# Result stores of the second pass moved from the SP queue to the GpSimd queue, in a raw-semaphore GNN kernel

A Trainium2 kernel in raw Bass, reviewed for correctness before it was run.

## The reference

~~~python
import numpy as np
import jax
import jax.numpy as jnp
def _softmax(x, axis=-1):
    return jax.nn.softmax(x, axis=axis)
def _gelu(x):
    return jax.nn.gelu(x, approximate=True)
def _silu(x):
    return jax.nn.silu(x)
def _sigmoid(x):
    return jax.nn.sigmoid(x)
def _layernorm(x, axis=-1, eps=1e-05):
    m = jnp.mean(x, axis=axis, keepdims=True)
    v = jnp.var(x, axis=axis, keepdims=True)
    return (x - m) / jnp.sqrt(v + eps)
def _scatter_add(tgt, idx, src, axis=0):
    return tgt.at[idx].add(src)
def _segment_sum(src, seg, n):
    return jax.ops.segment_sum(src, seg, n)
kernel_name = 'mk_adj_resnorm_d2_adj_r2_a3da42'
def setup_inputs(seed: int=0):
    np.random.seed(seed)
    _w = jnp.asarray
    def _rec_inputs():
        import jax
        import jax.numpy as jnp
        _gk = jax.random.key(seed)
        x = -9.806e-05 + 1 * jax.random.normal(jax.random.fold_in(_gk, 1), (4096, 64), jnp.float32)
        _a = jax.random.bernoulli(jax.random.fold_in(_gk, 2), 0.00390625, (4096, 4096))
        _a = jnp.logical_or(_a, jnp.swapaxes(_a, -1, -2))
        _a = jnp.logical_or(_a, jnp.eye(4096, dtype=bool))
        _af = _a.astype(jnp.float32)
        _af = _af * jax.random.uniform(jax.random.fold_in(_gk, 3), (4096, 4096), jnp.float32, 0.05, 5.41998)
        adj = _af
        return (x, adj)
    x, adj = _rec_inputs()
    def _L0_gnn_setup():
        import jax, jax.numpy as jnp
        import numpy as np
        N = 4096
        H = 64
        ALPHA = 0.2
        NEG_INF = -9000000000000000.0
        def gru_cell(x, h, w_ih, w_hh, b_ih, b_hh):
            gi = x @ w_ih.T + b_ih
            gh = h @ w_hh.T + b_hh
            ir, iz, inn = jnp.split(gi, 3, axis=1)
            hr, hz, hn = jnp.split(gh, 3, axis=1)
            r = jax.nn.sigmoid(ir + hr)
            z = jax.nn.sigmoid(iz + hz)
            n = jnp.tanh(inn + r * hn)
            return (1.0 - z) * n + z * h
        def gat(h, node_adj, edge_adj, W, a):
            hw = h @ W
            h_plus = (node_adj > 0).astype(hw.dtype) @ hw
            h_minus = (node_adj < 0).astype(hw.dtype) @ hw
            e_plus = jax.nn.leaky_relu(jnp.concatenate([h_plus, h_minus], axis=1) @ a, ALPHA)
            e_minus = jax.nn.leaky_relu(jnp.concatenate([h_minus, h_plus], axis=1) @ a, ALPHA)
            att = jnp.where(edge_adj > 0, e_plus, NEG_INF)
            att = jnp.where(edge_adj < 0, e_minus, att)
            att = jax.nn.softmax(att, axis=1)
            return att * edge_adj @ hw
        key = jax.random.key(seed)
        ks = jax.random.split(key, 12)
        f32 = jnp.float32
        inp = {'h': jax.random.normal(ks[0], (N, H), f32), 'node_adj': jax.random.normal(ks[1], (N, N), f32), 'edge_adj': jax.random.normal(ks[2], (N, N), f32), 'W_gat': jax.random.normal(ks[3], (H, H), f32) * (1.414 * np.sqrt(6.0 / (2 * H))), 'a_gat': jax.random.normal(ks[4], (2 * H, 1), f32) * (1.414 * np.sqrt(6.0 / (2 * H + 1))), 'w_ih_e': jax.random.normal(ks[5], (3 * H, 2 * H), f32) * 0.01, 'w_hh_e': jax.random.normal(ks[6], (3 * H, H), f32) * 0.01, 'b_ih_e': jnp.zeros((3 * H,), f32), 'b_hh_e': jnp.zeros((3 * H,), f32), 'w_ih_n': jax.random.normal(ks[7], (3 * H, H), f32) * 0.01, 'w_hh_n': jax.random.normal(ks[8], (3 * H, H), f32) * 0.01, 'b_ih_n': jnp.zeros((3 * H,), f32), 'b_hh_n': jnp.zeros((3 * H,), f32)}
        return inp
    _L0_gnn_all = _L0_gnn_setup()
    _L0_gnn_in = {k: v for k, v in _L0_gnn_all.items() if k in ('W_gat', 'a_gat', 'w_ih_e', 'w_hh_e', 'b_ih_e', 'b_hh_e', 'w_ih_n', 'w_hh_n', 'b_ih_n', 'b_hh_n')}
    del _L0_gnn_all
    def _L1_gnn_setup():
        import jax, jax.numpy as jnp
        import numpy as np
        N = 5000
        DIM = 64
        F_CONST = 1.0
        B_CONST = 0.1
        R_CONST = 0.01
        key = jax.random.key(seed)
        k1, k2 = jax.random.split(key)
        t = jnp.zeros((1,), dtype=jnp.float32)
        x = jax.random.uniform(k1, (N, DIM), dtype=jnp.float32)
        A = jax.random.uniform(k2, (N, N), dtype=jnp.float32)
        return {'t': t, 'x': x, 'A': A}
    _L1_gnn_all = _L1_gnn_setup()
    _L1_gnn_in = {k: v for k, v in _L1_gnn_all.items() if k in ('t',)}
    del _L1_gnn_all
    return {'x': x, 'adj': adj, 'L0_gnn_W_gat': _L0_gnn_in['W_gat'], 'L0_gnn_a_gat': _L0_gnn_in['a_gat'], 'L0_gnn_w_ih_e': _L0_gnn_in['w_ih_e'], 'L0_gnn_w_hh_e': _L0_gnn_in['w_hh_e'], 'L0_gnn_b_ih_e': _L0_gnn_in['b_ih_e'], 'L0_gnn_b_hh_e': _L0_gnn_in['b_hh_e'], 'L0_gnn_w_ih_n': _L0_gnn_in['w_ih_n'], 'L0_gnn_w_hh_n': _L0_gnn_in['w_hh_n'], 'L0_gnn_b_ih_n': _L0_gnn_in['b_ih_n'], 'L0_gnn_b_hh_n': _L0_gnn_in['b_hh_n'], 'L1_gnn_t': _L1_gnn_in['t']}
def reference(x, adj, L0_gnn_W_gat, L0_gnn_a_gat, L0_gnn_w_ih_e, L0_gnn_w_hh_e, L0_gnn_b_ih_e, L0_gnn_b_hh_e, L0_gnn_w_ih_n, L0_gnn_w_hh_n, L0_gnn_b_ih_n, L0_gnn_b_hh_n, L1_gnn_t):
    import jax
    import jax.numpy as jnp
    def _L0_gnn_ref(h, node_adj, edge_adj, W_gat, a_gat, w_ih_e, w_hh_e, b_ih_e, b_hh_e, w_ih_n, w_hh_n, b_ih_n, b_hh_n):
        import jax, jax.numpy as jnp
        import numpy as np
        N = 4096
        H = 64
        ALPHA = 0.2
        NEG_INF = -9000000000000000.0
        def gru_cell(x, h, w_ih, w_hh, b_ih, b_hh):
            gi = x @ w_ih.T + b_ih
            gh = h @ w_hh.T + b_hh
            ir, iz, inn = jnp.split(gi, 3, axis=1)
            hr, hz, hn = jnp.split(gh, 3, axis=1)
            r = jax.nn.sigmoid(ir + hr)
            z = jax.nn.sigmoid(iz + hz)
            n = jnp.tanh(inn + r * hn)
            return (1.0 - z) * n + z * h
        def gat(h, node_adj, edge_adj, W, a):
            hw = h @ W
            h_plus = (node_adj > 0).astype(hw.dtype) @ hw
            h_minus = (node_adj < 0).astype(hw.dtype) @ hw
            e_plus = jax.nn.leaky_relu(jnp.concatenate([h_plus, h_minus], axis=1) @ a, ALPHA)
            e_minus = jax.nn.leaky_relu(jnp.concatenate([h_minus, h_plus], axis=1) @ a, ALPHA)
            att = jnp.where(edge_adj > 0, e_plus, NEG_INF)
            att = jnp.where(edge_adj < 0, e_minus, att)
            att = jax.nn.softmax(att, axis=1)
            return att * edge_adj @ hw
        d_node = jnp.diag(node_adj)
        d_edge = jnp.diag(edge_adj)
        A_node = node_adj - jnp.diag(d_node)
        A_edge = edge_adj - jnp.diag(d_edge)
        node_support = jnp.concatenate([(A_node > 0).astype(h.dtype) @ h, (A_node < 0).astype(h.dtype) @ h], axis=1)
        edge_output = gru_cell(node_support, h, w_ih_e, w_hh_e, b_ih_e, b_hh_e)
        edge_support = gat(h, A_node, A_edge, W_gat, a_gat)
        node_output = gru_cell(edge_support, h, w_ih_n, w_hh_n, b_ih_n, b_hh_n)
        return d_edge[:, None] * edge_output + d_node[:, None] * node_output
    def _L1_gnn_ref(t, x, A):
        import jax, jax.numpy as jnp
        import numpy as np
        N = 5000
        DIM = 64
        F_CONST = 1.0
        B_CONST = 0.1
        R_CONST = 0.01
        Ax = A @ x
        outer = R_CONST * jnp.sum(x * Ax, axis=1, keepdims=True)
        return F_CONST - B_CONST * x - outer
    x = _layernorm(x + _L0_gnn_ref(x, adj, adj, L0_gnn_W_gat, L0_gnn_a_gat, L0_gnn_w_ih_e, L0_gnn_w_hh_e, L0_gnn_b_ih_e, L0_gnn_b_hh_e, L0_gnn_w_ih_n, L0_gnn_w_hh_n, L0_gnn_b_ih_n, L0_gnn_b_hh_n), axis=-1)
    x = _layernorm(x + _L1_gnn_ref(L1_gnn_t, x, adj), axis=-1)
    return x
_drawn_inputs = setup_inputs
def setup_inputs(seed=0):
    import zlib
    import numpy as np
    out = dict(_drawn_inputs(seed))
    spreads = {'L0_gnn_b_ih_e': (0.0, 0.1),
     'L0_gnn_b_hh_e': (0.0, 0.339),
     'L0_gnn_b_ih_n': (0.0, 0.1),
     'L0_gnn_b_hh_n': (0.0, 0.326)}
    factors = {'L0_gnn_w_hh_e': 3.096, 'L0_gnn_w_hh_n': 3.092}
    for name, (base, spread) in spreads.items():
        noise = np.random.default_rng([zlib.crc32(name.encode()), seed]).standard_normal(out[name].shape)
        drawn = base * np.exp(spread * noise) if base else spread * noise
        out[name] = jnp.asarray(drawn.astype(out[name].dtype))
    for name, factor in factors.items():
        out[name] = (out[name] * factor).astype(out[name].dtype)
    return out
~~~

## The kernel before

This version deadlocked:

~~~text
DeadlockException: Deadlock detected!
simulate(): machine quiescent with 58 timeline(s) still parked — deadlock:
  core 0 I-1356: parked on SemWait { wait: SyncWait { sync_type: semaphore, id: 132, ant_name: Some("s_var"), wait_mode: sem_ge_imm, wait_value: Some(12), wait_reg: None }, receive_overhead_ns: 35 }
  core 0 I-1358: parked on DeviceAcquire { device: Engine { engine: Pool, component: WAIT_STAGE }, role: OTHER, parts: DeviceParts { mask: 65535, mode: 0 } }
  core 0 I-1360: parked on DeviceAcquire { device: Engine { engine: Pool, component: WAIT_STAGE }, role: OTHER, parts: DeviceParts { mask: 65535, mode: 0 } }
  core 0 I-1362: parked on DeviceAcquire { device: Engine { engine: Pool, component: WAIT_STAGE }, role: OTHER, parts: DeviceParts { mask: 65535, mode: 0 } }
  core 0 I-1364: parked on DeviceAcquire { device: Engine { engine: Pool, component: WAIT_STAGE }, role: OTHER, parts: DeviceParts { mask: 65535, mode: 0 } }
  core 0 I-1683: parked on SemWait { wait: SyncWait { sync_type: semaphore, id: 146, ant_name: Some("s_free2"), wait_mode: sem_ge_imm, wait_value: Some(47), wait_reg: None }, receive_overhead_ns: 8 }
  core 0 I-1685: parked on DeviceAcquire { device: Engine { engine: Activation, component: WAIT_STAGE }, role: OTHER, parts: DeviceParts { mask: 65535, mode: 0 } }
  core 0 I-2322: parked on SemWait { wait: SyncWait { sync_type: semaphore, id: 152, ant_name: Some("s_out"), wait_mode: sem_ge_imm, wait_value: Some(16), wait_reg: None }, receive_overhead_ns: 7 }
[cut]
~~~

~~~python
import concourse.bass as bass
from concourse import mybir
from contextlib import ExitStack
NEG_INF = -9.0e15
ALPHA = 0.2
EPS = 1e-5
AWAY = 1.0 + 2.0 ** -12
def gnn_ode_kernel(nc: bass.Bass, adj_t, x_rows_d, x_t_d, diag_d, gat_d, w_gat_t_d, w_plus_d,
                   w_minus_d, w_h_d, bias_d, out):
    fp32, f32r, i32 = mybir.dt.float32, mybir.dt.float32r, mybir.dt.int32
    ALU, ACT, AX = mybir.AluOpType, mybir.ActivationFunctionType, mybir.AxisListType
    BLOCKS, UNITS, P, UT, BI = adj_t.shape
    N = BLOCKS * BI
    TILES = N // P
    CH = BI // P
    UPB = UNITS // BLOCKS
    H = 64
    UW = UT * BI
    RAW = 8
    RING = 4
    ctx = ExitStack()
    with ctx:
        def sb(name, shape, dt=fp32):
            return ctx.enter_context(nc.sbuf_tensor(name, shape, dt))
        def sem(name):
            return ctx.enter_context(nc.semaphore(name))
        raw = sb("raw", [P, RAW, UW])
        mask = sb("mask", [P, RING, UW], f32r)
        hi = sb("hi", [P, RING, UW], f32r)
        lo = sb("lo", [P, RING, UW], f32r)
        h_split = sb("h_split", [P, TILES, 2 * H], f32r)
        x1_split = sb("x1_split", [P, TILES, 2 * H], f32r)
        x_rows = sb("x_rows", [P, TILES, H])
        x1_rows = sb("x1_rows", [P, TILES, H])
        ax_part = sb("ax_part", [P, BLOCKS, BI])
        diag = sb("diag", [P, TILES])
        xt_raw = sb("xt_raw", [P, BI])
        xt_hi = sb("xt_hi", [P, BI])
        xt_split = sb("xt_split", [P, BI], f32r)
        ones = sb("ones", [P, P], f32r)
        ident = sb("ident", [P, P])
        pair_ident = sb("pair_ident", [P, H])
        zero_w = sb("zero_w", [P, P], f32r)
        gat = sb("gat", [H, 3 * H + 2])
        w_gat_t = sb("w_gat_t", [H, 2 * H])
        w_plus = sb("w_plus", [P, 3 * H])
        w_minus = sb("w_minus", [P, 3 * H])
        w_value = sb("w_value", [P, 3 * H])
        a_plus = sb("a_plus", [P, 2])
        a_minus = sb("a_minus", [P, 2])
        w_h_raw = sb("w_h_raw", [P, 4 * P])
        w_h_hi = sb("w_h_hi", [P, 4 * P], f32r)
        w_h_lo = sb("w_h_lo", [P, 4 * P], f32r)
        bias_raw = sb("bias_raw", [H, 4 * P])
        bias_split = sb("bias_split", [H, 4 * P], f32r)
        plus_sb = sb("plus_sb", [P, BI])
        value_sb = sb("value_sb", [P, BI])
        count_sb = sb("count_sb", [1, BI])
        minus_sb = sb("minus_sb", [P, BI])
        nvalue_sb = sb("nvalue_sb", [P, BI])
        ncount_sb = sb("ncount_sb", [1, BI])
        gates = sb("gates", [P, CH, 4, P])
        vals = sb("vals", [P, CH, 448])
        above = sb("above", [P, UNITS])
        above_max = sb("above_max", [P, 1])
        above_all = sb("above_all", [1, 1])
        has_minus = sb("has_minus", [1, BLOCKS], i32)
        leaky = sb("leaky", [P, CH, 2])
        absent = sb("absent", [P, CH, 2])
        top = sb("top", [P, CH, 1])
        expo = sb("expo", [P, CH, 3])
        cnt = sb("cnt", [P, CH, 3])
        norm = sb("norm", [P, CH, 1])
        att = sb("att", [P, CH, 3])
        y = sb("y", [P, CH, H])
        sq = sb("sq", [P, CH, H])
        mean = sb("mean", [P, CH, 1])
        var = sb("var", [P, CH, 1])
        rstd = sb("rstd", [P, CH, 1])
        neg_half = sb("neg_half", [P, CH, 1])
        ax_sb = sb("ax_sb", [P, BI])
        res = sb("res", [P, 2, CH, H])
        c_raw = gates[:, 0:1].rearrange("p a b c -> p (a b c)")
        c_mask = sb("c_mask", [P, BI], f32r)
        c_hi = sb("c_hi", [P, BI], f32r)
        c_lo = sb("c_lo", [P, BI], f32r)
        bank = [ctx.enter_context(nc.psum_tensor(f"bank{n}", [P, BI], fp32)) for n in range(8)]
        PLUS, COUNT, VALUE, AX1 = bank[0:4]
        EA, EB = bank[4:6], bank[6:8]
        s_raw = [sem(f"s_raw{n}") for n in range(RAW)]
        s_setup_d = sem("s_setup_d")
        s_const = sem("s_const")
        s_w = sem("s_w")
        s_wsplit = sem("s_wsplit")
        s_diag = sem("s_diag")
        s_tile = sem("s_tile")
        s_mask = sem("s_mask")
        s_hi = sem("s_hi")
        s_lo = sem("s_lo")
        s_free = sem("s_free")
        s_evac = sem("s_evac")
        s_above = sem("s_above")
        s_above_t = sem("s_above_t")
        s_flag = sem("s_flag")
        s_seen = sem("s_seen")
        s_xt_d = sem("s_xt_d")
        s_xt = sem("s_xt")
        s_ep = sem("s_ep")
        s_ep_out = sem("s_ep_out")
        s_expo = sem("s_expo")
        s_exp = sem("s_exp")
        s_gin = sem("s_gin")
        s_act = sem("s_act")
        s_nin = sem("s_nin")
        s_var = sem("s_var")
        s_rstd = sem("s_rstd")
        s_x1 = sem("s_x1")
        s_dve = sem("s_dve")
        s_pool = sem("s_pool")
        c_dma = sem("c_dma")
        c_diag = sem("c_diag")
        c_tile = sem("c_tile")
        c_dve = sem("c_dve")
        c_chain = sem("c_chain")
        c_used = sem("c_used")
        c_out = sem("c_out")
        s_hi2 = sem("s_hi2")
        s_lo2 = sem("s_lo2")
        s_free2 = sem("s_free2")
        s_ax = sem("s_ax")
        s_ax_sb = sem("s_ax_sb")
        s_fin = sem("s_fin")
        s_fin_rd = sem("s_fin_rd")
        s_res = sem("s_res")
        s_out = sem("s_out")
        PAIRS = [(J, I) for J in reversed(range(BLOCKS)) for I in range(J + 1)]
        UNITS2 = [(J, I, h) for J, I in PAIRS for h in range(UPB)]
        LOADS1 = BLOCKS * UNITS
        block = ctx.enter_context(nc.Block())
        def seen(eng):
            eng.sem_inc(s_seen, 1)
        def bc(ap, n):
            return ap.to_broadcast([P, CH, n])
        @block.sync
        def _(eng):
            def load(slot, src):
                eng.dma_start(raw[:, slot, :], src.rearrange("p t i -> p (t i)")).then_inc(s_raw[slot], 16)
            eng.dma_start(x_rows[:, :, :], x_rows_d).then_inc(s_setup_d, 16)
            for u in range(RAW):
                load(u, adj_t[0, u, :, :, :])
            with eng.Fori(0, BLOCKS - 1) as I:
                for u in range(UNITS):
                    eng.wait_ge(s_lo, UNITS * I + u + 1)
                    n = u + RAW
                    if n < UNITS:
                        load(n % RAW, adj_t[I, n, :, :, :])
                    else:
                        load(n % RAW, adj_t[I + 1, n - UNITS, :, :, :])
            for u in range(UNITS - RAW):
                eng.wait_ge(s_lo, UNITS * (BLOCKS - 1) + u + 1)
                load(u % RAW, adj_t[BLOCKS - 1, u + RAW, :, :, :])
            for n, (J, I, h) in enumerate(UNITS2):
                if n < RAW:
                    eng.wait_ge(s_lo, LOADS1 - RAW + n + 1)
                else:
                    eng.wait_ge(s_lo2, n - RAW + 1)
                load(n % RAW, adj_t[I, UPB * J + h, :, :, :])
            for n in range(BLOCKS):
                J = BLOCKS - 1 - n
                eng.wait_ge(s_res, n + 1)
                eng.dma_start(out[J * BI:(J + 1) * BI, :].rearrange("(c p) f -> p c f", p=P),
                              res[:, n % 2, :, :]).then_inc(s_out, 16)
            eng.wait_ge(s_out, 16 * BLOCKS)
        @block.gpsimd
        def _(eng):
            eng.memset(ident[:, :], 0.0).then_inc(s_pool, 1)
            eng.memset(pair_ident[:, :], 0.0).then_inc(s_pool, 1)
            eng.memset(neg_half[:, :, :], -0.5).then_inc(s_const, 1)
            eng.wait_ge(s_pool, 2)
            eng.affine_select(out=ident[:, :], in_=ident[:, :], compare_op=ALU.not_equal, fill=1.0,
                              base=0, pattern=[[-1, P]], channel_multiplier=1).then_inc(s_const, 1)
            eng.affine_select(out=pair_ident[:, :], in_=pair_ident[:, :], compare_op=ALU.not_equal,
                              fill=1.0, base=0, pattern=[[-1, H]], channel_multiplier=1).then_inc(s_pool, 1)
            eng.wait_ge(s_pool, 3)
            eng.affine_select(out=pair_ident[:, :], in_=pair_ident[:, :], compare_op=ALU.not_equal,
                              fill=1.0, base=-H, pattern=[[-1, H]], channel_multiplier=1).then_inc(s_const, 1)
            POOL0, POOL_PER = 3, 2
            def zero_diagonal(ap, q, s):
                part = ap[:, q * P:(q + 1) * P]
                eng.affine_select(out=part, in_=part, compare_op=ALU.not_equal, fill=0.0, base=0,
                                  pattern=[[-1, P]], channel_multiplier=1).then_inc(s, 1)
            with eng.Fori(0, BLOCKS) as I:
                for u in range(UNITS):
                    eng.wait_ge(s_raw[u % RAW], 16 * ((UNITS // RAW) * I + u // RAW + 1))
                    seen(eng)
                    with eng.If(I == u // UPB):
                        for t in range(UT):
                            zero_diagonal(raw[:, u % RAW, t * BI:(t + 1) * BI], UT * (u % UPB) + t, s_diag)
                        eng.wait_ge(s_diag, CH * I + UT * (u % UPB + 1))
                    eng.sem_inc(s_tile, 1)
                eng.dma_start(xt_raw[:, :], x_t_d[I]).then_inc(s_xt_d, 16)
                eng.wait_ge(s_xt_d, 16 * (I + 1))
                eng.wait_ge(s_ep, CH * I)
                seen(eng)
                eng.tensor_copy(xt_split[:, :], xt_raw[:, :]).then_inc(s_pool, 1)
                eng.wait_ge(s_pool, POOL_PER * I + POOL0 + 1)
                seen(eng)
                eng.tensor_copy(xt_hi[H:P, :], xt_split[H:P, :].bitcast(fp32)).then_inc(s_pool, 1)
                eng.wait_ge(s_pool, POOL_PER * I + POOL0 + 2)
                eng.tensor_tensor(xt_split[H:P, :], xt_raw[H:P, :], xt_hi[H:P, :],
                                  ALU.subtract).then_inc(s_xt, 1)
                eng.wait_ge(s_flag, I + 1)
                seen(eng)
                flag = eng.value_load(has_minus[0:1, bass.ds(I, 1)])
                with eng.If(flag > 0):
                    for J in range(BLOCKS):
                        for q in range(CH):
                            k = CH * J + q
                            eng.wait_ge(c_used, TILES * I + k)
                            eng.dma_start(c_raw, adj_t[I, k // UT, :, k % UT, :]).then_inc(c_dma, 16)
                            eng.wait_ge(c_dma, 16 * (TILES * I + k + 1))
                            seen(eng)
                            with eng.If(I == J):
                                zero_diagonal(c_raw, q, c_diag)
                                eng.wait_ge(c_diag, CH * I + q + 1)
                            eng.sem_inc(c_tile, 1)
                with eng.Else():
                    eng.sem_inc(c_dma, 16 * TILES)
                    eng.sem_inc(c_tile, TILES)
                    eng.sem_inc(c_diag, CH)
                eng.wait_ge(s_var, I + 1)
                eng.tensor_tensor(rstd[:, :, :], var[:, :, :], neg_half[:, :, :], ALU.pow).then_inc(s_rstd, 1)
            for n in range(BLOCKS):
                eng.wait_ge(s_var, BLOCKS + n + 1)
                eng.tensor_tensor(rstd[:, :, :], var[:, :, :], neg_half[:, :, :], ALU.pow).then_inc(s_rstd, 1)
        @block.scalar
        def _(eng):
            eng.dma_start(gat[:, :], gat_d).then_inc(s_setup_d, 16)
            eng.dma_start(w_gat_t[:, :], w_gat_t_d).then_inc(s_setup_d, 16)
            eng.dma_start(w_plus[:, :], w_plus_d).then_inc(s_setup_d, 16)
            eng.dma_start(w_minus[:, :], w_minus_d).then_inc(s_setup_d, 16)
            eng.dma_start(w_h_raw[:, :], w_h_d).then_inc(s_setup_d, 16)
            eng.dma_start(bias_raw[:, :], bias_d).then_inc(s_setup_d, 16)
            eng.dma_start(diag[:, :], diag_d).then_inc(s_setup_d, 16)
            eng.wait_ge(s_setup_d, 8 * 16)
            eng.activation(h_split[:, :, 0:H], x_rows[:, :, :], ACT.Copy).then_inc(s_wsplit, 1)
            eng.activation(w_h_hi[:, :], w_h_raw[:, :], ACT.Copy).then_inc(s_wsplit, 1)
            with eng.Fori(0, BLOCKS) as I:
                for u in range(UNITS):
                    g = UNITS * I + u
                    eng.wait_ge(s_tile, g + 1)
                    eng.wait_ge(s_free, g + 1)
                    eng.activation(hi[:, u % RING, :], raw[:, u % RAW, :], ACT.Copy,
                                   scale=AWAY).then_inc(s_hi, 1)
                eng.wait_ge(s_free, UNITS * (I + 1) + RING)
                eng.activation(plus_sb[:, :], PLUS[:, :], ACT.Copy).then_inc(s_evac, 1)
                eng.activation(ax_part[:, bass.ds(I, 1), :].rearrange("p a i -> p (a i)"), AX1[:, :],
                               ACT.Copy).then_inc(s_evac, 1)
                eng.wait_ge(s_flag, I + 1)
                seen(eng)
                flag = eng.value_load(has_minus[0:1, bass.ds(I, 1)])
                for c in range(CH):
                    eng.wait_ge(s_ep, CH * I + c + 1)
                    eng.activation(gates[:, c, :, :].rearrange("p g n -> p (g n)"), EA[c % 2][:, :],
                                   ACT.Copy).then_inc(s_ep_out, 1)
                    with eng.If(flag > 0):
                        eng.activation(vals[:, c, :], EB[c % 2][:, 0:448], ACT.Copy).then_inc(s_ep_out, 1)
                    with eng.Else():
                        eng.activation(vals[:, c, 0:195], EB[c % 2][:, 0:195], ACT.Copy).then_inc(s_ep_out, 1)
                eng.wait_ge(s_expo, I + 1)
                eng.activation(expo[:, :, :], expo[:, :, :], ACT.Exp).then_inc(s_exp, 1)
                eng.wait_ge(s_gin, I + 1)
                eng.activation(gates[:, :, 0:2, :], gates[:, :, 0:2, :], ACT.Tanh,
                               scale=0.5).then_inc(s_act, 1)
                eng.wait_ge(s_nin, I + 1)
                eng.activation(gates[:, :, 2, :], gates[:, :, 2, :], ACT.Tanh).then_inc(s_act, 1)
            fin = 0
            for n, (J, I, h) in enumerate(UNITS2):
                eng.wait_ge(s_raw[n % RAW], 16 * (LOADS1 // RAW + n // RAW + 1))
                eng.wait_ge(s_free2, n + 1)
                eng.activation(hi[:, n % RING, :], raw[:, n % RAW, :], ACT.Copy).then_inc(s_hi2, 1)
                if I == J and h == UPB - 1:
                    eng.wait_ge(s_ax, fin + 1)
                    if fin:
                        eng.wait_ge(s_fin, fin)
                    eng.activation(ax_sb[:, :], bank[J][:, :], ACT.Copy).then_inc(s_ax_sb, 1)
                    fin += 1
        @block.vector
        def _(eng):
            eng.wait_ge(s_setup_d, 8 * 16)
            eng.memset(mask[:, 0, 0:P].bitcast(fp32), 1.0).then_inc(s_dve, 1)
            eng.memset(zero_w[:, :].bitcast(fp32), 0.0).then_inc(s_const, 1)
            eng.memset(bias_split[:, :].bitcast(fp32), 0.0).then_inc(s_dve, 1)
            eng.wait_ge(s_dve, 2)
            eng.tensor_copy(ones[:, :], mask[:, 0, 0:P].bitcast(fp32)).then_inc(s_const, 1)
            eng.wait_ge(s_wsplit, 2)
            eng.tensor_tensor(h_split[:, :, H:2 * H], x_rows[:, :, :], h_split[:, :, 0:H].bitcast(fp32),
                              ALU.subtract).then_inc(s_wsplit, 1)
            eng.tensor_tensor(w_h_lo[:, :], w_h_raw[:, :], w_h_hi[:, :].bitcast(fp32),
                              ALU.subtract).then_inc(s_wsplit, 1)
            eng.tensor_copy(bias_split[0:2, :], bias_raw[0:2, :]).then_inc(s_wsplit, 1)
            eng.tensor_copy(bias_split[32:34, :], bias_raw[32:34, :]).then_inc(s_dve, 1)
            eng.wait_ge(s_dve, 3)
            eng.tensor_tensor(bias_split[32:34, :], bias_raw[32:34, :], bias_split[32:34, :].bitcast(fp32),
                              ALU.subtract).then_inc(s_wsplit, 1)
            eng.wait_ge(s_w, 1)
            eng.tensor_copy(w_value[:, :], EA[0][:, 0:3 * H]).then_inc(s_wsplit, 1)
            eng.tensor_copy(a_plus[:, :], EA[0][:, 3 * H:3 * H + 2]).then_inc(s_wsplit, 1)
            eng.tensor_copy(a_minus[:, 0:1], EA[0][:, 3 * H + 1:3 * H + 2]).then_inc(s_wsplit, 1)
            eng.tensor_copy(a_minus[:, 1:2], EA[0][:, 3 * H:3 * H + 1]).then_inc(s_wsplit, 1)
            BASE = 3
            PER_BLOCK = 34
            links = [0]
            def link(ins, at):
                links[0] += 1
                ins.then_inc(s_dve, 1)
                eng.wait_ge(s_dve, at + links[0])
            def layer_norm(at, norm_before):
                link(eng.reduce_sum(mean[:, :, :], y[:, :, :], AX.X), at)
                link(eng.tensor_scalar(mean[:, :, :], mean[:, :, :], 1.0 / H, None, ALU.mult), at)
                link(eng.tensor_tensor(y[:, :, :], y[:, :, :], bc(mean[:, :, :], H), ALU.subtract), at)
                link(eng.tensor_tensor(sq[:, :, :], y[:, :, :], y[:, :, :], ALU.mult), at)
                link(eng.reduce_sum(var[:, :, :], sq[:, :, :], AX.X), at)
                eng.tensor_scalar(var[:, :, :], var[:, :, :], 1.0 / H, EPS, ALU.mult, ALU.add).then_inc(s_var, 1)
                eng.wait_ge(s_rstd, norm_before + 1)
            with eng.Fori(0, BLOCKS) as I:
                for u in range(UNITS):
                    g = UNITS * I + u
                    eng.wait_ge(s_tile, g + 1)
                    eng.wait_ge(s_free, g + 1)
                    eng.wait_ge(s_hi, g + 1)
                    eng.tensor_scalar(mask[:, u % RING, :], raw[:, u % RAW, :], 0.0, None,
                                      ALU.is_gt).then_inc(s_mask, 1)
                    eng.tensor_tensor_reduce(out=lo[:, u % RING, :], in0=raw[:, u % RAW, :],
                                             in1=hi[:, u % RING, :].bitcast(fp32), scale=1.0, scalar=-3.0e38,
                                             op0=ALU.subtract, op1=ALU.max,
                                             accum_out=above[:, u:u + 1]).then_inc(s_lo, 1)
                at = PER_BLOCK * I + BASE
                links[0] = 0
                eng.wait_ge(s_free, UNITS * (I + 1) + RING)
                eng.tensor_copy(value_sb[:, :], VALUE[:, :]).then_inc(s_evac, 1)
                eng.tensor_copy(count_sb[:, :], COUNT[0:1, :]).then_inc(s_evac, 1)
                eng.wait_ge(s_lo, UNITS * (I + 1))
                eng.reduce_max(above_max[:, :], above[:, :], AX.X).then_inc(s_above, 1)
                eng.wait_ge(s_above_t, I + 1)
                link(eng.reduce_max(above_all[:, :], EB[0][0:1, 0:P], AX.X), at)
                eng.tensor_scalar(has_minus[0:1, bass.ds(I, 1)], above_all[:, :], 0.0, None,
                                  ALU.is_gt).then_inc(s_flag, 1)
                eng.wait_ge(s_flag, I + 1)
                seen(eng)
                flag = eng.value_load(has_minus[0:1, bass.ds(I, 1)])
                with eng.If(flag > 0):
                    with eng.Fori(0, TILES) as k:
                        n = TILES * I + k
                        eng.wait_ge(c_tile, n + 1)
                        eng.wait_ge(c_used, n)
                        eng.tensor_scalar(c_mask[:, :], c_raw, 0.0, None, ALU.is_lt).then_inc(c_dve, 1)
                        eng.tensor_scalar(c_hi[:, :], c_raw, 0.0, None, ALU.min).then_inc(c_dve, 1)
                        eng.wait_ge(c_dve, 3 * n + 2)
                        eng.scalar_tensor_tensor(c_lo[:, :], c_raw, 0.0, c_hi[:, :].bitcast(fp32),
                                                 ALU.min, ALU.subtract).then_inc(c_dve, 1)
                    eng.wait_ge(c_used, TILES * (I + 1))
                    eng.tensor_copy(minus_sb[:, :], EA[0][:, :]).then_inc(c_out, 1)
                    eng.tensor_copy(ncount_sb[:, :], EA[1][0:1, :]).then_inc(c_out, 1)
                    eng.tensor_copy(nvalue_sb[:, :], EB[1][:, :]).then_inc(c_out, 1)
                with eng.Else():
                    eng.sem_inc(c_dve, 3 * TILES)
                    eng.sem_inc(c_out, 3)
                eng.wait_ge(s_ep_out, 2 * CH * (I + 1))
                link(eng.tensor_copy(cnt[:, :, 0:1], vals[:, :, 194:195]), at)
                seen(eng)
                with eng.If(flag > 0):
                    eng.tensor_copy(cnt[:, :, 1:2], vals[:, :, 195:196]).then_inc(s_dve, 1)
                with eng.Else():
                    eng.memset(cnt[:, :, 1:2], 0.0).then_inc(s_dve, 1)
                links[0] += 1
                eng.wait_ge(s_dve, at + links[0])
                link(eng.tensor_tensor(cnt[:, :, 2:3], cnt[:, :, 0:1], cnt[:, :, 1:2], ALU.add), at)
                link(eng.tensor_scalar(cnt[:, :, 2:3], cnt[:, :, 2:3], -1.0, float(N), ALU.mult, ALU.add), at)
                link(eng.scalar_tensor_tensor(leaky[:, :, :], vals[:, :, 192:194], ALPHA, vals[:, :, 192:194],
                                              ALU.mult, ALU.max), at)
                link(eng.tensor_scalar(absent[:, :, :], cnt[:, :, 0:2], 0.0, 4 * NEG_INF, ALU.is_le, ALU.mult), at)
                link(eng.tensor_tensor(leaky[:, :, :], leaky[:, :, :], absent[:, :, :], ALU.add), at)
                link(eng.tensor_tensor(top[:, :, :], leaky[:, :, 0:1], leaky[:, :, 1:2], ALU.max), at)
                link(eng.tensor_scalar(top[:, :, :], top[:, :, :], NEG_INF, None, ALU.max), at)
                link(eng.tensor_tensor(expo[:, :, 0:2], leaky[:, :, :], bc(top[:, :, :], 2), ALU.subtract), at)
                eng.tensor_scalar(expo[:, :, 2:3], top[:, :, :], -1.0, NEG_INF, ALU.mult, ALU.add).then_inc(s_expo, 1)
                eng.wait_ge(s_exp, I + 1)
                link(eng.tensor_tensor(cnt[:, :, :], cnt[:, :, :], expo[:, :, :], ALU.mult), at)
                link(eng.reduce_sum(norm[:, :, :], cnt[:, :, :], AX.X), at)
                link(eng.reciprocal(norm[:, :, :], norm[:, :, :]), at)
                link(eng.tensor_tensor(att[:, :, 0:2], expo[:, :, 0:2], bc(norm[:, :, :], 2), ALU.mult), at)
                link(eng.tensor_tensor(att[:, :, 2:3], att[:, :, 1:2], att[:, :, 0:1], ALU.subtract), at)
                for c in range(CH):
                    g3 = gates[:, c, 0:3, H:P]
                    v3 = vals[:, c, 0:3 * H].rearrange("p (g f) -> p g f", g=3)
                    eng.scalar_tensor_tensor(g3, v3, att[:, c, 0:1], g3, ALU.mult, ALU.add).then_inc(s_dve, 1)
                links[0] += CH
                eng.wait_ge(s_dve, at + links[0])
                seen(eng)
                with eng.If(flag > 0):
                    for c in range(CH):
                        g3 = gates[:, c, 0:3, H:P]
                        v3 = vals[:, c, 256:256 + 3 * H].rearrange("p (g f) -> p g f", g=3)
                        eng.scalar_tensor_tensor(g3, v3, att[:, c, 2:3], g3, ALU.mult, ALU.add).then_inc(c_chain, 1)
                with eng.Else():
                    eng.sem_inc(c_chain, CH)
                eng.wait_ge(c_chain, CH * (I + 1))
                eng.sem_inc(s_gin, 1)
                eng.wait_ge(s_act, 2 * I + 1)
                link(eng.scalar_tensor_tensor(gates[:, :, 3, :], gates[:, :, 0, :], 1.0, gates[:, :, 3, :],
                                              ALU.add, ALU.mult), at)
                eng.scalar_tensor_tensor(gates[:, :, 2, :], gates[:, :, 3, :], 0.5, gates[:, :, 2, :],
                                         ALU.mult, ALU.add).then_inc(s_nin, 1)
                eng.wait_ge(s_act, 2 * I + 2)
                xb = x_rows[:, bass.ds(CH * I, CH), :]
                for net in range(2):
                    eng.tensor_tensor(gates[:, :, 3, net * H:(net + 1) * H], xb,
                                      gates[:, :, 2, net * H:(net + 1) * H], ALU.subtract).then_inc(s_dve, 1)
                links[0] += 2
                eng.wait_ge(s_dve, at + links[0])
                link(eng.scalar_tensor_tensor(gates[:, :, 1, :], gates[:, :, 1, :], 1.0, gates[:, :, 3, :],
                                              ALU.add, ALU.mult), at)
                link(eng.scalar_tensor_tensor(gates[:, :, 2, :], gates[:, :, 1, :], 0.5, gates[:, :, 2, :],
                                              ALU.mult, ALU.add), at)
                link(eng.tensor_tensor(y[:, :, :], gates[:, :, 2, 0:H], gates[:, :, 2, H:P], ALU.add), at)
                link(eng.tensor_tensor(y[:, :, :], y[:, :, :],
                                       diag[:, bass.ds(CH * I, CH)].rearrange("p (c o) -> p c o", o=1).to_broadcast([P, CH, H]),
                                       ALU.mult), at)
                link(eng.tensor_tensor(y[:, :, :], y[:, :, :], xb, ALU.add), at)
                layer_norm(at, I)
                x1b = x1_rows[:, bass.ds(CH * I, CH), :]
                link(eng.tensor_tensor(x1b, y[:, :, :], bc(rstd[:, :, :], H), ALU.mult), at)
                x1h = x1_split[:, bass.ds(CH * I, CH), 0:H]
                eng.tensor_copy(x1h, x1b).then_inc(s_x1, 1)
                eng.wait_ge(s_x1, 2 * I + 1)
                eng.tensor_tensor(x1_split[:, bass.ds(CH * I, CH), H:2 * H], x1b, x1h.bitcast(fp32),
                                  ALU.subtract).then_inc(s_x1, 1)
            assert links[0] == PER_BLOCK, links[0]
            links[0] = 0
            at = BASE + PER_BLOCK * BLOCKS
            def finish(n):
                J = BLOCKS - 1 - n
                x1b = x1_rows[:, CH * J:CH * (J + 1), :]
                eng.wait_ge(s_fin, n + 1)
                axp = bank[BLOCKS - 1][:, 0:CH * H].rearrange("p (c f) -> p c f", c=CH)
                eng.tensor_tensor(sq[:, :, :], axp, x1b, ALU.mult).then_inc(s_fin_rd, 1)
                eng.wait_ge(s_fin_rd, n + 1)
                link(eng.reduce_sum(mean[:, :, :], sq[:, :, :], AX.X), at)
                link(eng.tensor_scalar(mean[:, :, :], mean[:, :, :], 0.01, None, ALU.mult), at)
                link(eng.tensor_scalar(y[:, :, :], x1b, -0.1, 1.0, ALU.mult, ALU.add), at)
                link(eng.tensor_tensor(y[:, :, :], y[:, :, :], bc(mean[:, :, :], H), ALU.subtract), at)
                link(eng.tensor_tensor(y[:, :, :], y[:, :, :], x1b, ALU.add), at)
                layer_norm(at, BLOCKS + n)
                if n >= 2:
                    eng.wait_ge(s_out, 16 * (n - 1))
                eng.tensor_tensor(res[:, n % 2, :, :], y[:, :, :], bc(rstd[:, :, :], H),
                                  ALU.mult).then_inc(s_res, 1)
            fin = 0
            for n, (J, I, h) in enumerate(UNITS2):
                eng.wait_ge(s_hi2, n + 1)
                eng.tensor_tensor(lo[:, n % RING, :], raw[:, n % RAW, :], hi[:, n % RING, :].bitcast(fp32),
                                  ALU.subtract).then_inc(s_lo2, 1)
                if I == J and h == UPB - 1:
                    finish(fin)
                    fin += 1
        @block.tensor
        def _(eng):
            def mm(bank_, w, v, start=False, stop=True):
                return eng.matmul(bank_, w, v, start=start, stop=stop, skip_group_check=True)
            eng.sem_inc(s_free, RING)
            eng.wait_ge(s_setup_d, 8 * 16)
            mm(EA[0][:, 0:3 * H + 2], w_gat_t[:, :], gat[:, :], start=True).then_inc(s_w, 1)
            eng.wait_ge(s_wsplit, 10)
            eng.wait_ge(s_const, 5)
            with eng.Fori(0, BLOCKS) as I:
                for u in range(UNITS):
                    g = UNITS * I + u
                    J = u // UPB
                    s = u % RING
                    if u == 0:
                        eng.wait_ge(s_evac, 4 * I)
                        eng.wait_ge(s_hi, g + 1)
                        mm(AX1[:, :], zero_w[:, :], hi[:, s, 0:BI], start=True)
                    eng.wait_ge(s_mask, g + 1)
                    for t in range(UT):
                        j = UT * u + t
                        v = slice(t * BI, (t + 1) * BI)
                        mm(PLUS[:, :], h_split[:, j, :], mask[:, s, v], start=(j == 0))
                        mm(COUNT[:, :], ones[:, :], mask[:, s, v], start=(j == 0))
                    eng.wait_ge(s_lo, g + 1)
                    if J < BLOCKS - 1:
                        with eng.If(I > J):
                            eng.wait_ge(s_x1, 2 * (J + 1))
                            for t in range(UT):
                                j = UT * u + t
                                v = slice(t * BI, (t + 1) * BI)
                                mm(AX1[:, :], x1_split[:, j, :], hi[:, s, v])
                                mm(AX1[:, :], x1_split[:, j, :], lo[:, s, v])
                    for t in range(UT):
                        j = UT * u + t
                        v = slice(t * BI, (t + 1) * BI)
                        mm(VALUE[:, :], h_split[:, j, :], hi[:, s, v], start=(j == 0))
                        last = mm(VALUE[:, :], h_split[:, j, :], lo[:, s, v])
                    last.then_inc(s_free, 1)
                eng.wait_ge(s_above, I + 1)
                eng.wait_ge(s_ep_out, 2 * CH * I)
                eng.transpose(EB[0][0:1, 0:P], above_max[:, :], ident[:, :]).then_inc(s_above_t, 1)
                eng.wait_ge(s_flag, I + 1)
                seen(eng)
                flag = eng.value_load(has_minus[0:1, bass.ds(I, 1)])
                with eng.If(flag > 0):
                    for k in range(TILES):
                        eng.wait_ge(c_dve, 3 * (TILES * I + k + 1))
                        mm(EA[0][:, :], h_split[:, k, :], c_mask[:, :], start=(k == 0))
                        mm(EA[1][:, :], ones[:, :], c_mask[:, :], start=(k == 0))
                        mm(EB[1][:, :], h_split[:, k, :], c_hi[:, :], start=(k == 0))
                        mm(EB[1][:, :], h_split[:, k, :], c_lo[:, :]).then_inc(c_used, 1)
                with eng.Else():
                    eng.sem_inc(c_used, TILES)
                eng.wait_ge(c_out, 3 * (I + 1))
                eng.wait_ge(s_evac, 4 * (I + 1))
                eng.wait_ge(s_xt, I + 1)
                for c in range(CH):
                    cs = slice(c * P, (c + 1) * P)
                    A, B = EA[c % 2], EB[c % 2]
                    gate3 = A[:, 0:3 * P].rearrange("p (g n) -> p g n", g=3)[:, :, 0:H]
                    if c >= 2:
                        eng.wait_ge(s_ep_out, 2 * (CH * I + c - 1))
                    mm(A[:, :], ones[0:H, :], bias_split[:, :], start=True)
                    mm(A[:, :], xt_split[:, cs], w_h_hi[:, :])
                    mm(A[:, :], xt_split[:, cs], w_h_lo[:, :])
                    mm(gate3, plus_sb[:, cs], w_plus[:, :].rearrange("p (g f) -> p g f", g=3))
                    with eng.If(flag > 0):
                        mm(gate3, minus_sb[:, cs], w_minus[:, :].rearrange("p (g f) -> p g f", g=3))
                        mm(B[:, 256:256 + 3 * H], nvalue_sb[:, cs], w_value[:, :], start=True)
                        mm(B[:, 195:196], ncount_sb[:, cs], ident[0:1, 0:1], start=True)
                        mm(B[:, 192:194], minus_sb[:, cs], a_minus[:, :], start=True)
                        mm(B[:, 192:194], plus_sb[:, cs], a_plus[:, :])
                    with eng.Else():
                        mm(B[:, 192:194], plus_sb[:, cs], a_plus[:, :], start=True)
                    mm(B[:, 194:195], count_sb[:, cs], ident[0:1, 0:1], start=True)
                    mm(B[:, 0:3 * H], value_sb[:, cs], w_value[:, :], start=True).then_inc(s_ep, 1)
            eng.sem_inc(s_free2, RING)
            eng.wait_ge(s_ep_out, 2 * CH * BLOCKS)
            eng.wait_ge(s_x1, 2 * BLOCKS)
            def finish(n):
                J = BLOCKS - 1 - n
                eng.wait_ge(s_ax_sb, n + 1)
                if n:
                    eng.wait_ge(s_fin_rd, n)
                for c in range(CH):
                    o = bank[BLOCKS - 1][:, c * H:(c + 1) * H]
                    mm(o, ax_part[:, J, c * P:(c + 1) * P], pair_ident[:, :], start=True)
                    last = mm(o, ax_sb[:, c * P:(c + 1) * P], pair_ident[:, :])
                last.then_inc(s_fin, 1)
            fin = 0
            for n, (J, I, h) in enumerate(UNITS2):
                s = n % RING
                eng.wait_ge(s_lo2, n + 1)
                for t in range(UT):
                    j = UT * (UPB * J + h) + t
                    v = slice(t * BI, (t + 1) * BI)
                    mm(bank[I][:, :], x1_split[:, j, :], hi[:, s, v], start=(J == BLOCKS - 1 and h == 0 and t == 0))
                    last = mm(bank[I][:, :], x1_split[:, j, :], lo[:, s, v])
                last.then_inc(s_free2, 1)
                if I == J and h == UPB - 1:
                    eng.wait_ge(s_free2, RING + n + 1)
                    eng.sem_inc(s_ax, 1)
                    finish(fin)
                    fin += 1
def kernel(x, adj, L0_gnn_W_gat, L0_gnn_a_gat, L0_gnn_w_ih_e, L0_gnn_w_hh_e, L0_gnn_b_ih_e,
           L0_gnn_b_hh_e, L0_gnn_w_ih_n, L0_gnn_w_hh_n, L0_gnn_b_ih_n, L0_gnn_b_hh_n, L1_gnn_t):
    import numpy as np
    import concourse.bacc as bacc
    from concourse.bass_utils import run_bass_kernel_spmd as run
    N, H = x.shape
    P, BI, UT = 128, 512, 2
    B = N // BI
    x, adj = np.asarray(x), np.asarray(adj)
    def gates(e, n, parts):
        e3, n3 = (np.asarray(a).T.reshape(-1, 3, H) for a in (e, n))
        full = np.zeros((e3.shape[0], 4, 2, H), np.float32)
        for third, part in enumerate(parts):
            full[:, part, 0] = e3[:, third]
            full[:, part, 1] = n3[:, third]
        return full.reshape(-1, 8 * H)
    w_ih_e = np.asarray(L0_gnn_w_ih_e).T
    w_h = gates(L0_gnn_w_hh_e, L0_gnn_w_hh_n, (0, 1, 3))
    b_hh = gates(np.asarray(L0_gnn_b_hh_e)[:, None], np.asarray(L0_gnn_b_hh_n)[:, None], (0, 1, 3))
    b_ih = gates(np.asarray(L0_gnn_b_ih_e)[:, None], np.asarray(L0_gnn_b_ih_n)[:, None], (0, 1, 2))
    bias = np.zeros((H, 8 * H), np.float32)
    bias[0:2] = bias[32:34] = np.concatenate([b_hh, b_ih])
    a = np.asarray(L0_gnn_a_gat).reshape(2, H).T
    w_gat_t = np.asarray(L0_gnn_W_gat).T
    xt = np.ascontiguousarray(x.T).reshape(H, B, BI).transpose(1, 0, 2)
    arrays = {
        "adj_t": adj.reshape(B, BI, N // (UT * P), UT, P).transpose(0, 2, 4, 3, 1),
        "x_rows_d": x.reshape(N // P, P, H).transpose(1, 0, 2),
        "x_t_d": np.concatenate([xt, xt], axis=1),
        "diag_d": np.diagonal(adj).reshape(N // P, P).T,
        "gat_d": np.concatenate([np.asarray(L0_gnn_w_ih_n).T, a], axis=1),
        "w_gat_t_d": np.concatenate([w_gat_t, w_gat_t], axis=1),
        "w_plus_d": np.concatenate([w_ih_e[:H], w_ih_e[:H]]),
        "w_minus_d": np.concatenate([w_ih_e[H:], w_ih_e[H:]]),
        "w_h_d": np.concatenate([w_h, w_h]),
        "bias_d": bias,
    }
    arrays = {name: np.ascontiguousarray(v) for name, v in arrays.items()}
    nc = bacc.Bacc("TRN2", target_bir_lowering=False, num_devices=1)
    args = [nc.dram_tensor(name, v.shape, mybir.dt.from_np(v.dtype), kind="ExternalInput").ap()
            for name, v in arrays.items()]
    out = nc.dram_tensor("out", (N, H), mybir.dt.float32, kind="ExternalOutput").ap()
    gnn_ode_kernel(nc, *args, out)
    return run(nc, [arrays], core_ids=[0]).results[0]["out"]
~~~

## The change

The kernel computes a GRU/GAT layer and its layer norm in a first pass over the adjacency. A second pass finishes `A @ x1` by column blocks and writes the second layer norm. The edit takes the eight result stores off the SP queue, where they stood behind every second-pass load. It issues each one from GpSimd, right after that block's `rstd` and once `s_res` says the `res` half is written. Two `res` halves let a store overlap the next block's arithmetic.

~~~diff
--- before.py
+++ after.py
@@ -164,14 +164,8 @@
                     eng.wait_ge(s_lo, LOADS1 - RAW + n + 1)
                 else:
                     eng.wait_ge(s_lo2, n - RAW + 1)
                 load(n % RAW, adj_t[I, UPB * J + h, :, :, :])
-            for n in range(BLOCKS):
-                J = BLOCKS - 1 - n
-                eng.wait_ge(s_res, n + 1)
-                eng.dma_start(out[J * BI:(J + 1) * BI, :].rearrange("(c p) f -> p c f", p=P),
-                              res[:, n % 2, :, :]).then_inc(s_out, 16)
-            eng.wait_ge(s_out, 16 * BLOCKS)
         @block.gpsimd
         def _(eng):
             eng.memset(ident[:, :], 0.0).then_inc(s_pool, 1)
             eng.memset(pair_ident[:, :], 0.0).then_inc(s_pool, 1)
@@ -230,10 +224,15 @@
                     eng.sem_inc(c_diag, CH)
                 eng.wait_ge(s_var, I + 1)
                 eng.tensor_tensor(rstd[:, :, :], var[:, :, :], neg_half[:, :, :], ALU.pow).then_inc(s_rstd, 1)
             for n in range(BLOCKS):
+                J = BLOCKS - 1 - n
                 eng.wait_ge(s_var, BLOCKS + n + 1)
                 eng.tensor_tensor(rstd[:, :, :], var[:, :, :], neg_half[:, :, :], ALU.pow).then_inc(s_rstd, 1)
+                eng.wait_ge(s_res, n + 1)
+                eng.dma_start(out[J * BI:(J + 1) * BI, :].rearrange("(c p) f -> p c f", p=P),
+                              res[:, n % 2, :, :]).then_inc(s_out, 16)
+            eng.wait_ge(s_out, 16 * BLOCKS)
         @block.scalar
         def _(eng):
             eng.dma_start(gat[:, :], gat_d).then_inc(s_setup_d, 16)
             eng.dma_start(w_gat_t[:, :], w_gat_t_d).then_inc(s_setup_d, 16)
~~~

## The check

The check is the build for the chip, then a run in the instruction-level simulator with its race detector on. The run must end, and the outputs must be finite and agree with the reference within bounds. The ways it can end:

A. it passes
B. a data race: two accesses to the same memory (SBUF, PSUM or DRAM) that nothing orders, a PSUM bank conflict among them
C. a semaphore race: a wait that different increments can meet, or an increment or clear that is not ordered with a wait and can change what the wait sees
D. deadlock or hang: instructions wait on each other for ever, whether the build finds the cycle, the simulator stops, or the run times out
E. NaN or inf turns up in an output or on the way
F. wrong values: finite, but they differ from the reference by more than the check allows
G. a read of memory that was never written or still holds another tile's data, or an access out of bounds
H. the build refuses the kernel: no space, an operand or instruction that the hardware rules do not allow, or a check of the builder such as low-precision accumulation
I. the chip stops the program with an error

## The review, before the run

**Old cycle.** Vector in `finish(2)` waited for `s_out` ≥ 16. SP issued no store until all 72 second-pass loads were out, and all but the first eight of those loads wait on `s_lo2`, which Vector raises. Stores now follow `s_res` on GpSimd, whose tail has no loads.

**New order, traced.** For trip n, Pool waits `s_var` ≥ 8+n+1, writes `rstd`, waits `s_res` ≥ n+1 and issues store n. Vector in `finish(n)` raises `s_var`, waits `s_rstd` ≥ 8+n+1, waits `s_out` ≥ 16(n-1) for n ≥ 2, then raises `s_res`. Store n-2 is already issued by then, so there is no cycle. The last wait, 16*8 = 128, equals all eight stores.

**Checked and found safe**
- Raw slots: the first pass makes 8+112+8 = 128 loads, 16 per slot. The second pass waits for `16 * (LOADS1 // RAW + n // RAW + 1)`, with one load in flight per slot semaphore.
- Slot reuse: SP waits `s_lo2` ≥ n-RAW+1. Vector's `lo` follows Scalar's `hi` through `s_hi2`, so both readers are done.
- `hi`/`lo` ring: Scalar waits `s_free2` ≥ n+1, and Vector inherits that order through `s_hi2`.
- Banks: `bank[J]` is complete at pair (J,J), and later pairs use only lower banks. Bank 7 is reused only after `s_ax_sb`, then after `s_fin_rd`.
- `ax_sb`: Scalar waits `s_fin` before overwriting it.
- `rstd`/`var`: guarded by `s_var` and `s_rstd`. Pool's extra `s_res` wait also covers Vector's last read of `rstd`.
- Semaphores fed by two engines (`s_const` 5, `s_wsplit` 10, `s_evac` 4 per block) are waited on at full totals, or before the second engine adds to them.
- Layout: `res[P, c, f]` maps to `out` rows J*512 + c*128 + p, with no cast and disjoint DRAM ranges.
- Numerics: first-pass diagonals are zeroed; second-pass reloads keep them, as `A @ x` needs. `outer` is constant along a row, so the last layer norm almost removes it. The GRU, softmax counts and hi/lo splits match the reference.

**Least trusted: `s_out`.** Vector protects a `res` half with

`if n >= 2: eng.wait_ge(s_out, 16 * (n - 1))`

while every store does `.then_inc(s_out, 16)` on this one semaphore.

Take n = 2. Store 0 was issued after `s_res` = 1 and store 1 after `s_res` = 2. Vector raised both before reaching this wait. Pool does not wait on `s_out` between stores, and Vector in `finish(1)` does not either, since n < 2. Both stores may therefore be in flight when Vector asks for 16.

The intended meaning is "store 0 has left `res[:, 0]`", but increments from store 1 can meet the same count. At n = 3 the wait is 32, with stores 1 and 2 possibly open, and so on to n = 7.

The Trainium skill's page "DMA: Bandwidth & Descriptors" says a DMA's sixteen engines finish independently. It warns that two in-flight DMAs sharing a semaphore can satisfy an intermediate threshold together, and asks for one semaphore per in-flight slot. A common queue does not give completion order.

The kernel follows that rule for `s_raw[slot]`, and `s_xt_d` and `c_dma` have one DMA outstanding. `s_out` is the exception in that it is waited on below the full total of the DMAs that can be in flight on it. In practice a store finishes long before the next one is issued, so values would be right. A detector that works from ordering rather than timing should still object. The previous run stopped at this same wait before any store was issued, so it cannot have cleared the pattern.

A fix would be one semaphore per `res` half, or a Pool wait for `s_out` ≥ 16n before issuing store n. The main doubt is whether the detector treats same-queue DMAs as completing in order.

Chances: A 34%, B 7%, C 50%, D 3%, E 1%, F 3%, G 1%, H 1%, I 0%.

Forecast: C

## The result

The version failed with a semaphore race.

~~~text
SemaphoreRace: DVE (I-2322) waits for semaphore $152 s_out >= 16, which can be met by Pool (I-1335) (incremented it to 16) and also by Pool (I-1339) (incremented it to 32): on hardware the wait may pass after either.
~~~

## The repair

A later version passed the same check. Against the failing version:

~~~diff
--- before.py
+++ after.py
@@ -132,7 +132,7 @@
         s_fin = sem("s_fin")
         s_fin_rd = sem("s_fin_rd")
         s_res = sem("s_res")
-        s_out = sem("s_out")
+        s_out = [sem(f"s_out{n}") for n in range(2)]
         PAIRS = [(J, I) for J in reversed(range(BLOCKS)) for I in range(J + 1)]
         UNITS2 = [(J, I, h) for J, I in PAIRS for h in range(UPB)]
         LOADS1 = BLOCKS * UNITS
@@ -230,8 +230,9 @@
                 eng.tensor_tensor(rstd[:, :, :], var[:, :, :], neg_half[:, :, :], ALU.pow).then_inc(s_rstd, 1)
                 eng.wait_ge(s_res, n + 1)
                 eng.dma_start(out[J * BI:(J + 1) * BI, :].rearrange("(c p) f -> p c f", p=P),
-                              res[:, n % 2, :, :]).then_inc(s_out, 16)
-            eng.wait_ge(s_out, 16 * BLOCKS)
+                              res[:, n % 2, :, :]).then_inc(s_out[n % 2], 16)
+            for done in s_out:
+                eng.wait_ge(done, 16 * BLOCKS // 2)
         @block.scalar
         def _(eng):
             eng.dma_start(gat[:, :], gat_d).then_inc(s_setup_d, 16)
@@ -452,7 +453,7 @@
                 link(eng.tensor_tensor(y[:, :, :], y[:, :, :], x1b, ALU.add), at)
                 layer_norm(at, BLOCKS + n)
                 if n >= 2:
-                    eng.wait_ge(s_out, 16 * (n - 1))
+                    eng.wait_ge(s_out[n % 2], 16 * (n // 2))
                 eng.tensor_tensor(res[:, n % 2, :, :], y[:, :, :], bc(rstd[:, :, :], H),
                                   ALU.mult).then_inc(s_res, 1)
             fin = 0
~~~

## Why

**The fault.** One semaphore, `s_out`, counts the completions of stores from both halves of `res`. Pool issues each store with `.then_inc(s_out, 16)`. Vector guards reuse of a half with

`if n >= 2: eng.wait_ge(s_out, 16 * (n - 1))`

**Which wait the message names.** `16 * (n - 1)` equals 16 only at n = 2, and it is the only wait on `s_out` in Vector's program. DVE I-2322 is therefore the wait in `finish(2)`. It is meant to say that store 0 has finished reading `res[:, 0]`. The two Pool instructions, which took the semaphore to 16 and to 32, are the first two stores.

**Order of events.** Vector raises `s_res` to 1 in `finish(0)` and to 2 in `finish(1)`, with no `s_out` wait in either. Pool issues store 0 after `s_res` ≥ 1. It goes on to `eng.wait_ge(s_var, BLOCKS + n + 1)` and the `pow` for n = 1, waits for `s_res` ≥ 2 and issues store 1. Nothing on Pool waits for store 0 to finish before that.

Before the named wait, Vector passes `eng.wait_ge(s_rstd, norm_before + 1)` with the value 11. That increment comes from Pool's `pow` at n = 2, which stands after store 1 in Pool's program. Store 1 has therefore always been issued when Vector asks for 16, and nothing says that store 0 has completed.

Up to 32 increments may then arrive and the wait wants any 16 of them. For example, fourteen DMA engines may have finished store 0, and two of those also store 1. The sum is 16 while two engines still owe store 0. In the simulated run the first store did bring the count to 16. The checker objects because the second store could also have met the wait.

**The repair.** Three lines remove the fault together: the list `s_out = [sem(f"s_out{n}") for n in range(2)]`, the increment on `s_out[n % 2]`, and the wait `eng.wait_ge(s_out[n % 2], 16 * (n // 2))`.

At n = 2 Vector waits for `s_out[0]` ≥ 16, and only store 0 can have incremented it. Store 2 is the next user of that semaphore, and it needs `s_res` ≥ 3, which Vector raises after this wait. At n = 3 only store 1 can have met `s_out[1]` ≥ 16. At n = 4 the threshold 32 is the full total of stores 0 and 2. At n = 7 it is 48, the total of stores 1, 3 and 5. Each semaphore thus has at most one store in flight, and every threshold is the full total issued on it.

This cures the fault: the wait now means that the last store from this very half has landed. The two halves still overlap.

The closing loop over `s_out` follows from the split. Each semaphore receives four stores, so `16 * BLOCKS // 2` = 64 is its total. The old closing wait of 128 was already the total of all eight stores and was not at fault. No line of the repair is unrelated.

**Not settled.** The message names only the wait for 16. By the same arithmetic the waits at n = 3 to 7 of the failing version were ambiguous too, but no message shows it. The version before the change also put all stores on one `s_out`, but it deadlocked with I-2322 parked on `s_out` ≥ 16, so its run says nothing about this pattern. A Pool wait for `s_out` ≥ 16n before store n should also remove the ambiguity, at the cost of overlap between stores (not run).

## On a chip

It could do harm on a chip: Vector could pass the wait early and overwrite a `res` half that an unfinished store is still reading, which would put wrong rows in `out` with no error. This rests on the Trainium skill's page "DMA: Bandwidth & Descriptors", which reports stale data on trn2 when two DMAs in flight shared a semaphore. A block of second-pass work lies between these stores, so it may be rare here; nothing shown measures it.

## The review in hindsight

The review was right in letter and place. The deciding step was to ask which stores can be open at n = 2, and to conclude that "increments from store 1 can meet the same count". The tool names that wait and those two stores. The first fix the review offered, one semaphore per `res` half, is the repair that passed.

One step was right but could have been made stronger. "Both stores may therefore be in flight" rests on `s_res` and on the missing `s_out` waits. Vector's `s_rstd` wait for 11 sits behind Pool's `pow` at n = 2, which follows store 1 in program order. Store 1 is therefore certainly issued before the wait, while the completion of store 0 is not assured.

The 34% left on a pass came mainly from the doubt "whether the detector treats same-queue DMAs as completing in order". The review had already stated that a common queue gives no completion order. The message answers the doubt by naming two Pool stores as rivals for one wait.

## What to carry to other kernels

When stores or loads rotate through several buffers, count for each wait how many DMAs on that semaphore can already be issued when the waiter arrives. If that number times 16 exceeds the threshold, and no wait holds the later DMAs back until the earlier ones are complete, the wait does not identify one DMA, even when all of them come from one queue. Give each buffer slot its own semaphore, and check that every threshold is the full total that can have been issued on it by then. After a change that clears a deadlock, review the waits at and behind the old stopping point afresh, because the earlier run did not get past them.
